# A change to a kernel

A Trainium2 kernel in raw Bass. Each change is traced through the code before it is run; then its result is given, and at the end why.

## The inputs

From the reference program:

~~~python
kernel_name = 'mk_sandwich_d1_jaxref_r4_7a4c79'
_drawn_inputs = setup_inputs
def setup_inputs(seed: int=0):
    np.random.seed(seed)
    _w = jnp.asarray
    def _L0_attn_setup():
        import jax, jax.numpy as jnp
        import numpy as np
        B, N, D = (8, 256, 256)
        H = 16
        HD = D // H
        key = jax.random.key(seed)
        ks = jax.random.split(key, 5)
        s = 0.02
        return {'x': jax.random.normal(ks[0], (B, N, D), dtype=jnp.float32), 'w_attn': jax.random.normal(ks[1], (D, 3 * D), dtype=jnp.float32) * s, 'b_attn': jnp.zeros((3 * D,), dtype=jnp.float32), 'w_proj': jax.random.normal(ks[2], (D, D), dtype=jnp.float32) * s, 'b_proj': jnp.zeros((D,), dtype=jnp.float32)}
    _L0_attn_in = _L0_attn_setup()
    def _L0_ffn_setup():
        import jax, jax.numpy as jnp
        import numpy as np
        D_IN, D_HID = (256, 1024)
        def _ternary(key, shape):
            return jax.random.randint(key, shape, -1, 2).astype(jnp.float32)
        def _tlin(x, w, s):
            return jnp.einsum('bsi,oi->bso', x, w) * s
        key = jax.random.key(seed)
        ks = jax.random.split(key, 12)
        inv = lambda fan: 1.0 / np.sqrt(fan).astype(np.float32)
        return {'x': jax.random.normal(ks[0], (4, 512, D_IN), dtype=jnp.float32), 'w1_w': _ternary(ks[1], (D_HID, D_IN)), 'w1_s': jax.random.uniform(ks[2], (D_HID,), dtype=jnp.float32) * inv(D_IN), 'w2_w': _ternary(ks[3], (D_HID, D_IN)), 'w2_s': jax.random.uniform(ks[4], (D_HID,), dtype=jnp.float32) * inv(D_IN), 'h1_w': _ternary(ks[5], (D_HID, D_HID)), 'h1_s': jax.random.uniform(ks[6], (D_HID,), dtype=jnp.float32) * inv(D_HID), 'h2_w': _ternary(ks[7], (D_HID, D_HID)), 'h2_s': jax.random.uniform(ks[8], (D_HID,), dtype=jnp.float32) * inv(D_HID), 'w3_w': _ternary(ks[9], (D_IN, D_HID)), 'w3_s': jax.random.uniform(ks[10], (D_IN,), dtype=jnp.float32) * inv(D_HID)}
    _L0_ffn_in = _L0_ffn_setup()
    _d = {'L0_attn_x': _L0_attn_in['x'], 'L0_attn_w_attn': _L0_attn_in['w_attn'], 'L0_attn_b_attn': _L0_attn_in['b_attn'], 'L0_attn_w_proj': _L0_attn_in['w_proj'], 'L0_attn_b_proj': _L0_attn_in['b_proj'], 'L0_ffn_w1_w': _L0_ffn_in['w1_w'], 'L0_ffn_w1_s': _L0_ffn_in['w1_s'], 'L0_ffn_w2_w': _L0_ffn_in['w2_w'], 'L0_ffn_w2_s': _L0_ffn_in['w2_s'], 'L0_ffn_h1_w': _L0_ffn_in['h1_w'], 'L0_ffn_h1_s': _L0_ffn_in['h1_s'], 'L0_ffn_h2_w': _L0_ffn_in['h2_w'], 'L0_ffn_h2_s': _L0_ffn_in['h2_s'], 'L0_ffn_w3_w': _L0_ffn_in['w3_w'], 'L0_ffn_w3_s': _L0_ffn_in['w3_s']}
    _x0 = _d['L0_attn_x']
    _d['L0_attn_x'] = jax.random.normal(jax.random.fold_in(jax.random.key(seed), 1), (1, 4096, 256), dtype=_x0.dtype)
    del _x0
    return _d
def setup_inputs(seed=0):
    import zlib
    import numpy as np
    out = dict(_drawn_inputs(seed))
    spreads = {'L0_attn_b_attn': (0.0, 0.1), 'L0_attn_b_proj': (0.0, 0.1)}
    factors = {}
    for name, (base, spread) in spreads.items():
        noise = np.random.default_rng([zlib.crc32(name.encode()), seed]).standard_normal(out[name].shape)
        drawn = base * np.exp(spread * noise) if base else spread * noise
        out[name] = jnp.asarray(drawn.astype(out[name].dtype))
    for name, factor in factors.items():
        out[name] = (out[name] * factor).astype(out[name].dtype)
    return out
~~~

## The kernel

This version passes the check below. Parts that the changes do not touch are left out, as marked.

~~~python
from contextlib import ExitStack
import concourse.bass as bass
from concourse import mybir
F32 = mybir.dt.float32
BF = mybir.dt.bfloat16
FR = mybir.dt.float32r
I32 = mybir.dt.int32
ALU = mybir.AluOpType
ACT = mybir.ActivationFunctionType
AX = mybir.AxisListType
T = 4096
D = 256
H = 16
HD = 16
F = 1024
CW = 512
NC = T // CW
GH = 4
NG = H // GH
SLOTS = 4
PBN = 8
LSTEP = 3
# ... lines 23 to 52 stand in the diff
        self.e = e
        self.seen = {}
    def wait_ge(self, sem, value):
        if self.seen.get(sem.name, 0) < value:
            self.e.wait_ge(sem, value)
            self.seen[sem.name] = value
def row_max_times():
    clock = [0.0]
    for u, (g, c) in enumerate(UNITS):
        for kt in range(LENGTH[u]):
# ... lines 63 to 69 left out
    due = []
# ... lines 71 to 73 left out
        low = to_clock(max(BEGIN[NC - 1] - MARGIN, BEGIN[u - 3] + 2))
# ... lines 75 to 78 left out
    due = [to_step(v) for v in due[::-1]]
    for i in range(1, len(due)):
# ... lines 81 to 92 stand in the diff
    def advance(upto):
        nonlocal chunk, called, queued, at
        said = ""
        t = min(at, upto)
        while True:
            while chunk < NC:
                first = ends[chunk - 1] if chunk else -40
                if called >= per * (t - first) / (ends[chunk] - first) and t < ends[chunk]:
                    break
                said += "c"
                called += 1
                if called == CHUNK_CALLS + (0 if chunk else AHEAD_CALLS):
                    chunk, called = chunk + 1, 0
            while queued < len(due) and due[queued] < t:
                said += "p"
                queued += 1
            if t >= upto:
                break
            t = min(t + 0.1, upto)
        at = t
        turns.append(said)
    step = 0
    for u in range(NU):
        if u and NC <= u + SLOTS - 1 < NU:
            unloaded.append(u + SLOTS - 1)
        for kt in range(LENGTH[u]):
            loads.append([])
# ... lines 120 to 143 stand in the diff
        ahead = turned(c + 1) if c + 1 < NC else iter(())
# ... lines 145 to 155 stand in the diff
    h2hi = nc.dram_tensor("h2_hi", (F, F), F32, kind="Internal").ap()
    lows = {n: nc.dram_tensor(f"low_{n}", shape, F32, kind="Internal").ap()
# ... lines 158 to 160 left out
    with ctx:
        def sb(name, shape, dt=F32):
            return ctx.enter_context(nc.sbuf_tensor(name, shape, dt))
        def sem(name):
            return ctx.enter_context(nc.semaphore(name))
        base = -(-nc.sbuf_base // 32) * 32
        sb("area", [128, 18432 + 16384 + 8192 + 8704])
        def at(name, first, n, dt=F32):
# ... lines 169 to 176 stand in the diff
        wst = at("wst", A0 + 14336 + 3072, 1024, FR)
        h2r = at("h2r", A1, 8192, FR)
# ... lines 179 to 184 left out
        accs = sb("accs", [128, 1])
        one = sb("one", [128, 1])
        flag = sb("flag", [1, 1])
# ... lines 188 to 194 stand in the diff
        stats = sb("stats", [128, 4, 6])
        mv = sb("mv", [128, 4, 2])
# ... lines 197 to 222 stand in the diff
        H1 = wres[:, 4096:12288].rearrange("p (k n) -> p k n", k=8)
        W3 = wres[:, 12288:14336].rearrange("p (k n) -> p k n", k=8)
        H2 = h2r[:, :].rearrange("p (k n) -> p k n", k=8)
        WP = tail[:, 0:512].rearrange("p (k n) -> p k n", k=2)
# ... lines 227 to 235 left out
        XX = [late3[:, 1024 * b:1024 + 1024 * b].rearrange("p (i d) -> p i d", i=4)
              for b in range(2)]
        YY = late3[:, 2048:3072].rearrange("p (i d) -> p i d", i=4)
        OT = late3[:, 3072:4096].rearrange("p (k t) -> p k t", k=2)
        ZZ = late3[:, 3072:4096].rearrange("p (i d) -> p i d", i=4)
        BP = late3[:, 4096:4352]
# ... lines 242 to 246 left out
        HA = [har[:, 4096 * i:4096 * i + 4096].rearrange("p (k t) -> p k t", k=8) for i in range(2)]
        HB = [hbr[:, 4096 * i:4096 * i + 4096].rearrange("p (k t) -> p k t", k=8) for i in range(2)]
        WL = wlr[:, :]
        s_id = sem("s_id")
        s_w = sem("s_w")
        s_c = sem("s_c")
        s_g = sem("s_g")
        s_ko = sem("s_ko")
# ... lines 255 to 257 left out
        s_vv = sem("s_vv")
        s_pw = sem("s_pw")
        s_xn = sem("s_xn")
# ... lines 261 to 271 stand in the diff
        s_kl = [sem(f"s_k{g}") for g in range(NG)]
        s_ql = [sem(f"s_q{s}") for s in range(SLOTS)]
        s_ap = sem("s_ap")
        s_mx = sem("s_mx")
        s_mt = sem("s_mt")
        s_ms = sem("s_ms")
        s_mw = [sem("s_mw0"), sem("s_mw1")]
        s_mr = [sem(f"s_mr{s}") for s in range(SLOTS)]
        s_sT = sem("s_sT")
        s_ex = sem("s_ex")
        s_pv = sem("s_pv")
# ... lines 283 to 293 left out
        s_fl = sem("s_fl")
# ... lines 295 to 344 left out
        bank_of = {}
        def tensor_program(e):
            w = Lane(e)
            ring_free = [(s_c, 4)] * len(MXB)
            taken = 0
            def take(what):
# ... lines 351 to 416 stand in the diff
                yield
                for i in range(4):
                    w.wait_ge(s_on, 2 * n + 2)
# ... lines 420 to 427 stand in the diff
                g, c = UNITS[u]
                off = 128 * max(0, kt - 4 * c)
                w.wait_ge(s_ex, 4 * step + 4)
                w.wait_ge(s_oc, u)
                w.wait_ge(s_ve, 4 * (kt // 4) + 4)
# ... lines 433 to 439 left out
            def beat(n):
                for kind in turns[n]:
                    next(chunks if kind == "c" else maxima)
# ... lines 443 to 450 left out
            step = 0
# ... lines 452 to 479 stand in the diff
                    step += 1
# ... lines 481 to 487 stand in the diff
                    next(early, None)
# ... lines 489 to 493 left out
            w.wait_ge(s_ex, NSC)
# ... lines 495 to 502 left out
            def take(what):
                nonlocal taken
                r = taken % 8
                taken += 1
                bank_of[what] = ps[:, r, :]
                if free8[r]:
                    w.wait_ge(*free8[r])
                return r, bank_of[what]
# ... lines 511 to 598 left out
        def vector_program(e):
# ... lines 600 to 622 left out
            def turned(c):
                X = INX[c % 2]
                w.wait_ge(s_x[c % 2], 16 * (c // 2 + 1))
                yield from norm_steps([X[:, i, :] for i in range(4)])
                yield
                for i in range(4):
                    w.wait_ge(s_pw, norms)
                    e.tensor_scalar(X[:, i, :], X[:, i, :], mv[:, i, 0:1], rstd[:, i:i + 1],
# ... lines 631 to 682 stand in the diff
                                yield
            def row_max(u, c, n):
                bank = bank_of["rows", u]
# ... lines 686 to 706 stand in the diff
                dn = DN0 if n == 0 else DN
                for k in range(2):
                    w.wait_ge(s_in[b], 32 * (n // 2 + 1))
                    w.wait_ge(s_dr[b], 256 * (n // 2 + 1))
                    e.tensor_tensor(OT[:, k, :], OT[:, k, :], dn[:, k, :],
                                    ALU.mult).then_inc(s_on, 1)
                    yield
                for i in range(4):
                    w.wait_ge(s_pj, 4 * n + i + 1)
# ... lines 716 to 722 stand in the diff
                yield from norm_steps([YY[:, i, :] for i in range(4)])
                for i in range(4):
                    w.wait_ge(s_pw, norms)
                    e.tensor_scalar(YY[:, i, :], YY[:, i, :], mv[:, i, 0:1], rstd[:, i:i + 1],
                                    ALU.subtract, ALU.mult).then_inc(s_yn, 1)
# ... lines 728 to 751 left out
            def beat(n):
                for kind in turns[n]:
                    next(chunks if kind == "c" else maxima)
            early = iter(())
# ... lines 756 to 769 stand in the diff
                        next(early, None)
            for _ in early:
                pass
            def two_parts(bank, dst, n, j, m):
                w.wait_ge(s_sp, 24 * n + j + 1)
                e.tensor_tensor(dst[1][:, m, :], bank, dst[0][:, m, :],
                                ALU.subtract).then_inc(s_sq, 1)
# ... lines 777 to 809 left out
            for n in range(NC):
# ... lines 811 to 838 left out
                for i in range(4):
                    w.wait_ge(s_l4, 4 * n + i + 1)
                    w.wait_ge(s_pj, 4 * min(n + 2, NC))
                    e.tensor_tensor(ZZ[:, i, :], bank_of["w3", n, i][:, 0:D], S3,
                                    ALU.mult).then_inc(s_z, 1)
# ... lines 844 to 846 left out
        def scalar_program(e):
            w = Lane(e)
# ... lines 849 to 860 stand in the diff
                    if kind == "qk":
# ... lines 862 to 875 stand in the diff
                if u >= 2:
                    w.wait_ge(s_os[u % 2], os_done(u - 2))
                e.copy(OB[:, u % 2, :], ps[:, OUB, :]).then_inc(s_oc, 1)
            def split():
                for n, name, src, res, kk, ks, js in split_tiles():
# ... lines 881 to 888 stand in the diff
                    e.copy(flat(HI) if res is None else res[:, ks, js],
# ... lines 890 to 900 left out
            def beat(n):
                for kind in turns[n]:
                    next(chunks if kind == "c" else maxima)
            step = 0
# ... lines 905 to 919 stand in the diff
                    if step > SPLIT_FROM and step % 2:
# ... lines 921 to 936 left out
            for n in range(NC):
# ... lines 938 to 957 left out
                for m in range(8):
                    w.wait_ge(s_mm, 32 * n + 25 + m)
                    bank = bank_of["h2", n, m]
                    e.activation(bank, bank, ACT.Gelu, scale=G2[:, m:m + 1]).then_inc(s_hc, 1)
# ... lines 962 to 964 left out
                if n + 1 < NC:
# ... lines 966 to 993 stand in the diff
                w.wait_ge(s_wh, n + 1)
                if n:
                    w.wait_ge(s_wd, 16 * n)
                    w.wait_ge(s_wa, n)
                e.tensor_tensor(flat(LO), flat(STG[n % 2]),
                                flat(HI) if res is None else res[:, ks, js],
                                ALU.subtract).then_inc(s_wb, 1)
            for n in range(NC, 4 * NC):
                root(n)
        def sync_program(e):
            w = Lane(e)
            def dma(dst, src):
                dst, src = (a.bitcast(F32) if a.dtype == FR else a for a in (dst, src))
                return e.dma_start(dst, src)
            dma(idf[:, :], ident).then_inc(s_id, 16)
            dma(wa, w_attn.rearrange("(k p) n -> p k n", p=128)).then_inc(s_w, 16)
            dma(ba[:, :], b_qk).then_inc(s_w, 16)
            dma(bv, b_attn[2 * D:3 * D].rearrange("(a n) -> a n", a=1)
# ... lines 1012 to 1053 stand in the diff
                    for _ in range(PIECES[u]):
# ... lines 1055 to 1068 stand in the diff
                w.wait_ge(s_oc, u + 1)
                for h in range(GH):
                    dma(oscr[16 * (GH * g + h):16 * (GH * g + h) + 16, c * CW:(c + 1) * CW],
                        OB[32 * h:32 * h + 16, u % 2, :]).then_inc(s_os[u % 2], 16)
# ... lines 1073 to 1081 stand in the diff
                    dma(dst, src).then_inc(s_wl, 16)
                dma(S3, w3_s.rearrange("(a n) -> a n", a=1).to_broadcast(
                    [128, D])).then_inc(s_wl, 16)
# ... lines 1085 to 1146 left out
            def beat(n):
                for kind in turns[n]:
                    next(chunks if kind == "c" else maxima)
            early = iter(())
            step = 0
            for u, (g, c) in enumerate(UNITS):
# ... lines 1153 to 1165 stand in the diff
                    if step > SPLIT_FROM and step % 2:
# ... lines 1167 to 1187 left out
            def dma(dst, src):
                dst, src = (a.bitcast(F32) if a.dtype == FR else a for a in (dst, src))
                return e.dma_start(dst, src)
# ... lines 1191 to 1318 left out
~~~

## The check

Each version is built for the chip and then run in the instruction-level simulator with its race detector on. The run must end, and the outputs must be finite and agree with the reference within bounds. A version can fail by a data race, a semaphore race, a deadlock, NaN or inf, wrong values, a read of memory that it has not written, or a refusal by the build. The simulator fills memory that was never written with NaN and refuses most reads of bytes that still belong to an earlier tile.

## Change 1, to the kernel above

~~~diff
--- before.py
+++ after.py
@@ -23,30 +23,28 @@
 ORDERS = [[0, 1, 2, 3, 4, 5, 6, 7], [6, 0, 7, 1, 5, 2, 4, 3],
           [3, 4, 2, 5, 1, 7, 0, 6], [7, 6, 5, 4, 3, 2, 1, 0]]
 RATE = 1.5
-LEAD = 5.0
+LEAD = 6.0
 LEAD_END = 9.0
-PIECE = 0.6
+PIECE = 1.2
 STB = [0, 1, 2]
-MXB = [3, 4, 5, 6]
+MXB = [3, 5]
 OUB = 7
 PAHEAD = 4
 MARGIN = 3
 NEG = -1.0e30
-LOWEST = -3.0e38
-ONES = 1.0019378662109375
 EPS = 1e-5
-KPART = [0, 0, 1, 0, 2, 1]
-QPART = [0, 1, 0, 2, 0, 1]
-ROWS = 96
+KPART = [0, 0, 1]
+QPART = [0, 1, 0]
+ROWS = 48
 UNITS = [(g, c) for g in range(NG) for c in ORDERS[g]]
 NU = len(UNITS)
 LENGTH = [4 * c + 4 for _, c in UNITS]
 BEGIN = [sum(LENGTH[:u]) for u in range(NU + 1)]
 STEPS = BEGIN[NU]
-PIECES = [4 * GH * (c + 1) for _, c in UNITS]
+PIECES = [2 * GH * (c + 1) for _, c in UNITS]
 PBEGIN = [sum(PIECES[:u]) for u in range(NU + 1)]
 ORDER = list(range(NC - 1, -1, -1))
-AHEAD_CALLS, CHUNK_CALLS = 14, 23
+AHEAD_CALLS, CHUNK_CALLS = 13, 11
 SPLIT_FROM = 84
 class Lane:
     def __init__(self, e):
@@ -81,12 +79,12 @@
         due[i] = max(due[i], due[i - 1])
     for u in range(NC - 1, -1, -1):
         n = LENGTH[u]
-        due = [BEGIN[u] - n - MARGIN + i / 4 for i in range(4 * n)] + due
+        due = [BEGIN[u] - n - MARGIN + i / 2 for i in range(2 * n)] + due
     return due
 def beats():
     due = row_max_times()
     ends = [-15, -10] + [2 * c * c - 2 * c - 7 - PAHEAD for c in range(2, NC)]
-    per = 60
+    per = 29
     chunk = called = queued = 0
     at = -40
     turns, loads, unloaded = [], [], []
@@ -120,24 +118,18 @@
             while unloaded and chunk == NC:
                 loads[step].append(unloaded.pop(0))
             advance(step)
-            for h in range(GH):
-                advance(step + (h + 1) / 4)
+            for p in range(2):
+                advance(step + (p + 1) / 2)
             step += 1
     return turns, loads
 def stages():
-    for n in range(8):
-        if n < 4:
-            yield "qk", n
-        if n in (4, 6):
-            yield "v", n - 4
-        if 1 <= n < 5:
-            yield "first", n - 1
-        if 2 <= n < 6:
-            yield "rest", n - 2
-        if 3 <= n < 7:
-            yield "second", n - 3
-        if 4 <= n < 8:
-            yield "third", n - 4
+    for n in range(4):
+        yield "qk", n
+        if n:
+            yield "low", n - 1
+    yield "low", 3
+    yield "v", 0
+    yield "v", 2
 def inputs(turned, projected):
     yield from turned(0)
     for c in range(NC):
@@ -145,11 +137,12 @@
         for _ in projected(c):
             yield
             next(ahead, None)
+            next(ahead, None)
         yield
 def build(nc, x, w_attn, b_attn, b_qk, w_proj, b_proj, w1t, w1_s, w2t, w2_s, h1t, h1_s, h2t, h2_s,
           w3t, w3_s, ident, out):
-    scr = nc.dram_tensor("qk_parts", (3, 2 * D, T), BF, kind="Internal").ap()
-    mscr = nc.dram_tensor("row_max", (NG * NC, 3, GH * CW), BF, kind="Internal").ap()
+    scr = nc.dram_tensor("qk_parts", (2, 2 * D, T), F32, kind="Internal").ap()
+    mscr = nc.dram_tensor("row_max", (NG * NC, 2, GH * CW), F32, kind="Internal").ap()
     oscr = nc.dram_tensor("attn_out", (D, T), F32, kind="Internal").ap()
     dscr = nc.dram_tensor("attn_den", (NC, H, CW), F32, kind="Internal").ap()
     rscr = nc.dram_tensor("attn_rec", (NC, H, CW), F32, kind="Internal").ap()
@@ -169,8 +162,9 @@
             return nc.alloc_sbuf_tensor_at(name, [128, n], dt, offset=base + 4 * first)
         A0, A1, A2, A3 = 0, 18432, 18432 + 16384, 18432 + 16384 + 8192
         r4 = at("r4", A0, 18432)
-        r1 = at("r1", A1, 16384)
-        r2 = at("r2", A2, 8192)
+        ks = at("ks", A1, 16384, FR)
+        qs = at("qs", A2, 4096, FR)
+        pb = at("pb", A2 + 4096, 4096)
         V = at("V", A3, 8704)[:, :].rearrange("p (t h d) -> p t h d", t=T // 128, h=H)
         wres = at("wres", A0, 14336, FR)
         tail = at("tail", A0 + 14336, 3072)
@@ -188,7 +182,7 @@
         idf = sb("idf", [128, 128])
         idb = sb("idb", [128, 128], BF)
         mask_k = sb("mask_k", [128, 128], BF)
-        mask_q = sb("mask_q", [128, 512], BF)
+        mask_q = sb("mask_q", [128, 128], BF)
         wa = r4[:, 14336:15872].rearrange("p (k n) -> p k n", k=2)
         ba = sb("ba", [128, 4])
         bv = r4[:, 15872:16128]
@@ -197,26 +191,23 @@
         ve = sb("ve", [128, 4])
         rstd = sb("rstd", [128, 4])
         half = sb("half", [128, 4])
-        mp = sb("mp", [128, 2, 16, NC])
+        mp = sb("mp", [128, 2, GH, 4, NC])
         mm = sb("mm", [128, 16])
-        m1 = sb("m1", [16, 3, 128], BF)
-        mr = sb("mr", [16, 128])
+        m1 = sb("m1", [16, 2, 128], FR)
         ps = ctx.enter_context(nc.psum_tensor("ps", [128, 8, 512], F32))
-        KS = r1[:, :].bitcast(BF).rearrange("p (b h t) -> p b h t", b=2, h=GH)
-        QS = r2[:, 0:4096].bitcast(BF).rearrange("p (s h t) -> p s h t", s=SLOTS, h=GH)
-        PB = r2[:, 4096:8192].rearrange("p (n t) -> p n t", n=PBN)
+        KS = ks[:, :].rearrange("p (b h t) -> p b h t", b=2, h=2)
+        QS = qs[:, :].rearrange("p (s h t) -> p s h t", s=SLOTS, h=2)
+        PB = pb[:, :].rearrange("p (n t) -> p n t", n=PBN)
         def cut(b):
-            v = r4[:, 7168 * b:7168 * b + 7168]
+            v = r4[:, 7168 * b:7168 * b + 2048]
             return (v[:, 0:1024].rearrange("p (i d) -> p i d", i=4),
                     v[:, 1024:2048].rearrange("p (k t) -> p k t", k=2),
-                    v[:, 2048:4096].rearrange("p (f t) -> p f t", f=4),
-                    [v[:, 4096 + 1024 * i:5120 + 1024 * i].bitcast(BF)
-                     .rearrange("p (f t) -> p f t", f=4) for i in range(3)])
+                    at(f"parts{b}", A0 + 7168 * b + 2048, 4096, FR)[:, :].rearrange(
+                        "p (i f t) -> p i f t", i=2, f=4))
         bufs = [cut(0), cut(1)]
         INX = [b[0] for b in bufs]
         INT = [b[1] for b in bufs]
-        T0 = [b[2] for b in bufs]
-        TP = [b[3] for b in bufs]
+        TP = [b[2] for b in bufs]
         OB = tail[:, 2048:3072].rearrange("p (b t) -> p b t", b=2)
         W1 = wres[:, 0:2048].rearrange("p (k n) -> p k n", k=2)
         W2 = wres[:, 2048:4096].rearrange("p (k n) -> p k n", k=2)
@@ -261,11 +252,8 @@
         s_tr = sem("s_tr")
         s_xt = sem("s_xt")
         s_qk = sem("s_qk")
-        s_t0 = sem("s_t0")
-        s_p1 = sem("s_p1")
-        s_p2 = sem("s_p2")
-        s_p3 = sem("s_p3")
-        s_p4 = sem("s_p4")
+        s_hi = sem("s_hi")
+        s_lo = sem("s_lo")
         s_v = sem("s_v")
         s_ve = sem("s_ve")
         s_scr = [sem("s_scr0"), sem("s_scr1")]
@@ -351,66 +339,78 @@
                 nonlocal taken
                 r = taken % len(MXB)
                 taken += 1
-                bank_of[what] = ps[:, MXB[r], :]
+                bank_of[what] = ps[:, MXB[r]:MXB[r] + 2, :]
                 w.wait_ge(*ring_free[r])
                 return r, bank_of[what]
             def turned(c):
                 for _ in range(12):
                     yield
+                w.wait_ge(s_id, 16)
+                w.wait_ge(s_xn, 4 * c + 4)
+                r, bank = take(("turn", c))
                 for k in range(2):
-                    w.wait_ge(s_id, 16)
-                    w.wait_ge(s_xn, 4 * c + 4)
-                    r, bank = take(("turn", c, k))
                     for i in range(4):
-                        e.transpose(bank[:, 128 * i:128 * i + 128],
-                                    INX[c % 2][:, i, 128 * k:128 * k + 128],
-                                    idf[:, :]).then_inc(s_tr, 1)
-                    ring_free[r] = (s_xt, 2 * c + k + 1)
-                    yield
+                        mm_ = e.transpose(bank[:, k, 128 * i:128 * i + 128],
+                                          INX[c % 2][:, i, 128 * k:128 * k + 128], idf[:, :])
+                mm_.then_inc(s_tr, 1)
+                ring_free[r] = (s_xt, c + 1)
+                yield
             def projected(c):
                 for kind, f in stages():
                     if kind == "qk":
-                        w.wait_ge(s_xt, 2 * c + 2)
+                        w.wait_ge(s_xt, c + 1)
                         w.wait_ge(s_w, 48)
-                        r, bank = take(("qk", c, f))
+                        if f % 2 == 0:
+                            r, bank = take(("qk", c, f // 2))
+                            ring_free[r] = (s_lo, 4 * c + f + 2)
                         for k in range(2):
-                            mm_ = e.matmul(bank, wa[:, k, 128 * f:128 * f + 128],
+                            mm_ = e.matmul(bank[:, f % 2, :], wa[:, k, 128 * f:128 * f + 128],
                                            INT[c % 2][:, k, :], start=(k == 0), stop=(k == 1))
                         mm_.then_inc(s_qk, 1)
-                        ring_free[r] = (s_t0, 4 * c + f + 1)
                     if kind == "v":
-                        r, bank = take(("v", c, f))
+                        if f == 0:
+                            r, bank = take(("v", c))
+                            ring_free[r] = (s_ve, 4 * c + 4)
                         for i in (f, f + 1):
-                            o = bank[:, 256 * (i % 2):256 * (i % 2) + 256]
+                            o = bank[:, i // 2, 256 * (i % 2):256 * (i % 2) + 256]
                             for k in range(2):
                                 mm_ = e.matmul(o, INT[c % 2][:, k, 128 * i:128 * i + 128],
                                                wa[:, k, 2 * D:3 * D], start=(k == 0),
                                                stop=(k == 1))
                             mm_.then_inc(s_v, 1)
-                        ring_free[r] = (s_ve, 4 * c + f + 2)
                     yield
             def pieces():
                 n = 0
                 for u, (g, c) in enumerate(UNITS):
-                    for h in range(GH):
+                    for p in range(2):
                         for qt in range(4):
                             for k in range(c + 1):
                                 wide = CW if k < c else 128 * (qt + 1)
                                 w.wait_ge(s_ql[u % SLOTS], 96 * (u // SLOTS + 1))
                                 w.wait_ge(s_kl[g], 96 * (k + 1))
                                 r, bank = take(("piece", n))
-                                e.matmul(bank[:, 0:wide],
-                                         QS[0:ROWS, u % SLOTS, h, 128 * qt:128 * qt + 128],
-                                         KS[0:ROWS, g % 2, h, CW * k:CW * k + wide], start=True,
-                                         stop=True).then_inc(s_ap, 1)
+                                for j in range(2):
+                                    rows = slice(64 * j, 64 * j + ROWS)
+                                    mm_ = e.matmul(
+                                        bank[:, j, 0:wide],
+                                        QS[rows, u % SLOTS, p, 128 * qt:128 * qt + 128],
+                                        KS[rows, g % 2, p, CW * k:CW * k + wide], start=True,
+                                        stop=k < c, tile_position=(64 * j, 0))
+                                if k == c:
+                                    w.wait_ge(s_c, 3)
+                                    w.wait_ge(s_g, 2)
+                                    for j in range(2):
+                                        mm_ = e.matmul(bank[:, j, wide - 128:wide], idb[:, :],
+                                                       mask_q[:, :], start=False, stop=True)
+                                mm_.then_inc(s_ap, 1)
                                 n += 1
                                 ring_free[r] = (s_mx, n)
                                 if n == PBEGIN[u + 1]:
                                     r, bank = take(("rows", u))
-                                    w.wait_ge(s_ms, 5 * u + 1)
-                                    e.transpose(bank[0:16, 0:128], mm[:, :],
+                                    w.wait_ge(s_ms, 3 * u + 1)
+                                    e.transpose(bank[0:16, 0, 0:128], mm[:, :],
                                                 idf[:, :]).then_inc(s_mt, 1)
-                                    ring_free[r] = (s_ms, 5 * u + 3)
+                                    ring_free[r] = (s_ms, 3 * u + 3)
                                 yield
             def front_a(n, take):
                 yield
@@ -420,8 +420,8 @@
                     w.wait_ge(s_wl, 96)
                     r, bank = take(("proj", n, i))
                     for k in range(2):
-                        mm_ = e.matmul(bank[:, 0:D], OT[:, k, 128 * i:128 * i + 128], WP[:, k, :],
-                                       start=(k == 0), stop=(k == 1))
+                        mm_ = e.matmul(bank[:, 0, 0:D], OT[:, k, 128 * i:128 * i + 128],
+                                       WP[:, k, :], start=(k == 0), stop=(k == 1))
                     mm_.then_inc(s_pj, 1)
                     yield r, (s_y, 4 * n + i + 1)
             def values(step, u, kt):
@@ -452,28 +452,30 @@
             late = None
             for u, (g, c) in enumerate(UNITS):
                 for kt in range(LENGTH[u]):
-                    beat(5 * step)
+                    beat(3 * step)
                     off = 128 * max(0, kt - 4 * c)
-                    for h in range(GH):
-                        n = 4 * step + h
-                        bank = ps[:, STB[n % len(STB)], :]
-                        w.wait_ge(s_ex, n + 1 - len(STB)) if n >= len(STB) else None
-                        w.wait_ge(s_mr[u % SLOTS], 16 * (u // SLOTS + 1))
+                    for p in range(2):
+                        w.wait_ge(s_mr[u % SLOTS], 32 * (u // SLOTS + 1))
                         w.wait_ge(s_ql[u % SLOTS], 96 * (u // SLOTS + 1))
                         w.wait_ge(s_kl[g], 96 * (kt // 4 + 1))
-                        w.wait_ge(s_g, 6)
-                        if g % 2:
-                            w.wait_ge(s_ko, 1)
-                        mm_ = e.matmul(bank[:, off:CW],
-                                       KS[0:ROWS + 3, g % 2, h, 128 * kt:128 * kt + 128],
-                                       QS[0:ROWS + 3, u % SLOTS, h, off:CW], start=True,
-                                       stop=kt < 4 * c)
+                        n = 4 * step + 2 * p
+                        for j in range(2):
+                            rows = slice(64 * j, 64 * j + ROWS + 2)
+                            if n + j >= len(STB):
+                                w.wait_ge(s_ex, n + j + 1 - len(STB))
+                            mm_ = e.matmul(ps[:, STB[(n + j) % len(STB)], off:CW],
+                                           KS[rows, g % 2, p, 128 * kt:128 * kt + 128],
+                                           QS[rows, u % SLOTS, p, off:CW], start=True,
+                                           stop=kt < 4 * c, tile_position=(64 * j, 0))
+                            if kt < 4 * c:
+                                mm_.then_inc(s_sT, 1)
                         if kt >= 4 * c:
                             w.wait_ge(s_c, 3)
-                            mm_ = e.matmul(bank[:, off:off + 128], idb[:, :], mask_k[:, :],
-                                           start=False, stop=True)
-                        mm_.then_inc(s_sT, 1)
-                        beat(5 * step + h + 1)
+                            w.wait_ge(s_g, 4)
+                            for j in range(2):
+                                e.matmul(ps[:, STB[(n + j) % len(STB)], off:off + 128], idb[:, :],
+                                         mask_k[:, :], start=False, stop=True).then_inc(s_sT, 1)
+                        beat(3 * step + p + 1)
                     if late is not None:
                         values(*late)
                     late = (step, u, kt)
@@ -481,7 +483,7 @@
                     if u == NU - 4 and kt == 0:
                         w.wait_ge(s_fl, 1)
                         r, bank = take("flag")
-                        e.matmul(bank[0:1, 0:1], accs[:, :], one[:, :], start=True,
+                        e.matmul(bank[0:1, 0, 0:1], accs[:, :], one[:, :], start=True,
                                  stop=True).then_inc(s_fl, 1)
                         ring_free[r] = (s_fl, 3)
                         early = early_front()
@@ -631,52 +633,37 @@
                                     ALU.subtract, ALU.mult).then_inc(s_xn, 1)
                     yield
                 yield
-                yield
             def projected(c):
                 b = c % 2
                 for kind, f in stages():
                     if kind == "v":
                         for i in (f, f + 1):
-                            w.wait_ge(s_v, 4 * c + f + 2)
+                            w.wait_ge(s_v, 4 * c + i + 1)
                             w.wait_ge(s_w, 48)
-                            w.wait_ge(s_g, 6)
+                            w.wait_ge(s_g, 7)
                             e.tensor_tensor(
                                 V[:, 4 * c + i, :, 0:HD],
-                                bank_of["v", c, f][:, 256 * (i % 2):256 * (i % 2) + 256].rearrange(
-                                    "p (h d) -> p h d", h=H),
+                                bank_of["v", c][:, i // 2, 256 * (i % 2):256 * (i % 2) + 256]
+                                .rearrange("p (h d) -> p h d", h=H),
                                 bv.rearrange("p (h d) -> p h d", h=H), ALU.add).then_inc(s_ve, 1)
-                    if kind == "rest":
-                        w.wait_ge(s_p1, 4 * c + f + 1)
-                        e.tensor_tensor(T0[b][:, f, :], T0[b][:, f, :], TP[b][0][:, f, :],
-                                        ALU.subtract).then_inc(s_p2, 1)
-                    if kind == "second":
-                        w.wait_ge(s_p2, 4 * c + f + 1)
-                        e.tensor_copy(TP[b][1][:, f, :], T0[b][:, f, :]).then_inc(s_p3, 1)
-                    if kind == "third":
-                        w.wait_ge(s_p3, 4 * c + f + 1)
-                        e.tensor_tensor(TP[b][2][:, f, :], T0[b][:, f, :], TP[b][1][:, f, :],
-                                        ALU.subtract).then_inc(s_p4, 1)
+                    if kind == "low":
+                        w.wait_ge(s_hi, 4 * c + f + 1)
+                        e.scalar_tensor_tensor(
+                            out=TP[b][:, 1, f, :], in0=bank_of["qk", c, f // 2][:, f % 2, :],
+                            scalar=ba[:, f:f + 1], in1=TP[b][:, 0, f, :].bitcast(F32), op0=ALU.add,
+                            op1=ALU.subtract).then_inc(s_lo, 1)
                     yield
             def pieces():
                 n = 0
                 for u, (g, c) in enumerate(UNITS):
-                    for h in range(GH):
+                    for p in range(2):
                         for qt in range(4):
                             for k in range(c + 1):
                                 wide = CW if k < c else 128 * (qt + 1)
-                                bank = bank_of["piece", n]
-                                dst = mp[:, u % 2, 4 * h + qt, k:k + 1]
                                 w.wait_ge(s_ap, n + 1)
-                                if k < c:
-                                    e.tensor_reduce(dst, bank[:, 0:wide], AX.X,
-                                                    ALU.max).then_inc(s_mx, 1)
-                                else:
-                                    w.wait_ge(s_g, 2)
-                                    if n:
-                                        w.wait_ge(s_mx, n)
-                                    e.tensor_tensor_reduce(
-                                        bank[:, 0:wide], bank[:, 0:wide], mask_q[:, 512 - wide:512],
-                                        1.0, LOWEST, ALU.add, ALU.max, dst).then_inc(s_mx, 1)
+                                e.tensor_reduce(mp[:, u % 2, 2 * p:2 * p + 2, qt, k],
+                                                bank_of["piece", n][:, :, 0:wide], AX.X,
+                                                ALU.max).then_inc(s_mx, 1)
                                 n += 1
                                 if n == PBEGIN[u + 1]:
                                     row_max(u, c, n)
@@ -686,21 +673,17 @@
                 w.wait_ge(s_mx, n)
                 if u:
                     w.wait_ge(s_mt, u)
-                e.tensor_reduce(mm[:, :], mp[:, u % 2, :, 0:c + 1], AX.X, ALU.max).then_inc(s_ms, 1)
+                e.tensor_reduce(mm[:, :], mp[:, u % 2, :, :, 0:c + 1], AX.X,
+                                ALU.max).then_inc(s_ms, 1)
                 w.wait_ge(s_mt, u + 1)
                 if u:
                     w.wait_ge(s_mw[(u - 1) % 2], 16 * ((u - 1) // 2 + 1))
-                e.tensor_scalar(m1[:, 0, :], bank[0:16, 0:128], -1.0, None,
+                e.tensor_scalar(m1[:, 0, :], bank[0:16, 0, 0:128], -1.0, None,
                                 ALU.mult).then_inc(s_ms, 1)
-                w.wait_ge(s_ms, 5 * u + 2)
-                e.scalar_tensor_tensor(out=mr[:, :], in0=bank[0:16, 0:128], scalar=-1.0,
-                                       in1=m1[:, 0, :], op0=ALU.mult,
+                w.wait_ge(s_ms, 3 * u + 2)
+                e.scalar_tensor_tensor(out=m1[:, 1, :], in0=bank[0:16, 0, 0:128], scalar=-1.0,
+                                       in1=m1[:, 0, :].bitcast(F32), op0=ALU.mult,
                                        op1=ALU.subtract).then_inc(s_ms, 1)
-                w.wait_ge(s_ms, 5 * u + 3)
-                e.tensor_copy(m1[:, 1, :], mr[:, :]).then_inc(s_ms, 1)
-                w.wait_ge(s_ms, 5 * u + 4)
-                e.tensor_tensor(m1[:, 2, :], mr[:, :], m1[:, 1, :],
-                                ALU.subtract).then_inc(s_ms, 1)
             def front_a(n):
                 b = n % 2
                 X = XX[b]
@@ -716,7 +699,8 @@
                     w.wait_ge(s_bp, 16)
                     if n:
                         w.wait_ge(s_t3, 2 * n)
-                    e.tensor_tensor(YY[:, i, :], bank_of["proj", n, i][:, 0:D], BP,
+                    bank = bank_of["proj", n, i]
+                    e.tensor_tensor(YY[:, i, :], bank[:, 0, 0:D] if n == 0 else bank[:, 0:D], BP,
                                     ALU.add).then_inc(s_y, 1)
                     yield
                 w.wait_ge(s_y, 4 * n + 4)
@@ -756,14 +740,14 @@
             step = 0
             for u in range(NU):
                 for kt in range(LENGTH[u]):
-                    for j in range(5):
-                        beat(5 * step + j)
+                    for j in range(3):
+                        beat(3 * step + j)
                     step += 1
                     if u == NU - 4 and kt == 0:
                         w.wait_ge(s_wa, NS)
                         e.tensor_reduce(accs[:, :], acc[:, :], AX.X, ALU.add).then_inc(s_fl, 1)
                         w.wait_ge(s_fl, 2)
-                        e.tensor_copy(flag[:, :], bank_of["flag"][0:1, 0:1]).then_inc(s_fl, 1)
+                        e.tensor_copy(flag[:, :], bank_of["flag"][0:1, 0, 0:1]).then_inc(s_fl, 1)
                         early = early_front()
                     next(early, None)
                     if u > NU - 4:
@@ -849,12 +833,11 @@
             def turned(c):
                 for _ in range(12):
                     yield
-                for k in range(2):
-                    w.wait_ge(s_tr, 8 * c + 4 * k + 4)
-                    if c >= 2:
-                        w.wait_ge(s_v, 4 * (c - 2) + 4)
-                    e.copy(INT[c % 2][:, k, :], bank_of["turn", c, k]).then_inc(s_xt, 1)
-                    yield
+                w.wait_ge(s_tr, c + 1)
+                if c >= 2:
+                    w.wait_ge(s_v, 4 * (c - 2) + 4)
+                e.copy(INT[c % 2], bank_of["turn", c]).then_inc(s_xt, 1)
+                yield
             def projected(c):
                 b = c % 2
                 for kind, f in stages():
@@ -862,14 +845,9 @@
                         w.wait_ge(s_qk, 4 * c + f + 1)
                         w.wait_ge(s_w, 48)
                         if c >= 2:
-                            w.wait_ge(s_p4, 4 * (c - 2) + 4)
-                        e.activation(T0[b][:, f, :], bank_of["qk", c, f], ACT.Identity,
-                                     bias=ba[:, f:f + 1]).then_inc(s_t0, 1)
-                    if kind == "first":
-                        w.wait_ge(s_t0, 4 * c + f + 1)
-                        if c >= 2:
-                            w.wait_ge(s_scr[b], 48 * (c // 2))
-                        e.copy(TP[b][0][:, f, :], T0[b][:, f, :]).then_inc(s_p1, 1)
+                            w.wait_ge(s_scr[b], 32 * (c // 2))
+                        e.activation(TP[b][:, 0, f, :], bank_of["qk", c, f // 2][:, f % 2, :],
+                                     ACT.Identity, bias=ba[:, f:f + 1]).then_inc(s_hi, 1)
                     yield
             def flush(u, steps):
                 w.wait_ge(s_pv, steps)
@@ -881,8 +859,8 @@
                     flat = lambda a: a.rearrange("p (k n) -> p k n", k=kk)
                     yield
                     w.wait_ge(s_wx[n % 2], 16 * (n // 2 + 1))
-                    w.wait_ge(s_scr[0], 192)
-                    w.wait_ge(s_scr[1], 192)
+                    w.wait_ge(s_scr[0], 128)
+                    w.wait_ge(s_scr[1], 128)
                     w.wait_ge(s_v, 32)
                     if res is None and n > H2_TILES[0]:
                         w.wait_ge(s_we, 16 * (n - H2_TILES[0]))
@@ -905,15 +883,16 @@
             for u, (g, c) in enumerate(UNITS):
                 for kt in range(LENGTH[u]):
                     off = 128 * max(0, kt - 4 * c)
-                    beat(5 * step)
-                    for h in range(GH):
-                        n = 4 * step + h
-                        w.wait_ge(s_sT, n + 1)
-                        if step >= 2:
-                            w.wait_ge(s_pv, step - 1)
-                        e.activation(PB[:, n % PBN, off:CW], ps[:, STB[n % len(STB)], off:CW],
-                                     ACT.Exp, scale=HD ** -0.5).then_inc(s_ex, 1)
-                        beat(5 * step + h + 1)
+                    beat(3 * step)
+                    for p in range(2):
+                        for h in (2 * p, 2 * p + 1):
+                            n = 4 * step + h
+                            w.wait_ge(s_sT, n + 1)
+                            if step >= 2:
+                                w.wait_ge(s_pv, step - 1)
+                            e.activation(PB[:, n % PBN, off:CW], ps[:, STB[n % len(STB)], off:CW],
+                                         ACT.Exp, scale=HD ** -0.5).then_inc(s_ex, 1)
+                        beat(3 * step + p + 1)
                     if kt == 0 and u:
                         flush(u - 1, step)
                     step += 1
@@ -966,28 +945,37 @@
                     front_b(n + 1)
         def gpsimd_program(e):
             w = Lane(e)
+            def root(n):
+                w.wait_ge(s_vv, n + 1)
+                e.tensor_tensor(rstd[:, :], ve[:, :], half[:, :], ALU.pow).then_inc(s_pw, 1)
             e.memset(mask_q[:, :], 0.0).then_inc(s_g, 1)
             w.wait_ge(s_g, 1)
-            e.affine_select(out=mask_q[:, 384:512], in_=mask_q[:, 384:512], compare_op=ALU.is_ge,
-                            fill=NEG, base=0, pattern=[[-1, 128]],
-                            channel_multiplier=1).then_inc(s_g, 1)
-            w.wait_ge(s_g, 2)
+            e.affine_select(out=mask_q[:, :], in_=mask_q[:, :], compare_op=ALU.is_ge, fill=NEG,
+                            base=0, pattern=[[-1, 128]], channel_multiplier=1).then_inc(s_g, 1)
             e.memset(mask_k[:, :], 0.0).then_inc(s_g, 1)
             w.wait_ge(s_g, 3)
             e.affine_select(out=mask_k[:, :], in_=mask_k[:, :], compare_op=ALU.is_ge, fill=NEG,
                             base=0, pattern=[[1, 128]], channel_multiplier=-1).then_inc(s_g, 1)
-            w.wait_ge(s_g, 4)
-            e.memset(r1[ROWS:ROWS + 3, 0:8192], ONES).then_inc(s_g, 1)
-            w.wait_ge(s_g, 5)
+            for n, rows in enumerate((slice(32, 64), slice(96, 128))):
+                w.wait_ge(s_g, 4 + n)
+                e.memset(KS[rows, 0, :, 0:CW].bitcast(F32), 1.0).then_inc(s_g, 1)
+            w.wait_ge(s_g, 6)
             e.memset(V[:, :, :, HD:HD + 1], 1.0).then_inc(s_g, 1)
-            w.wait_ge(s_g, 6)
-            e.memset(r1[ROWS:ROWS + 3, 8192:16384], ONES).then_inc(s_ko, 1)
+            w.wait_ge(s_c, 1)
+            w.wait_ge(s_g, 7)
+            root(0)
+            w.wait_ge(s_pw, 1)
+            for n, rows in enumerate((slice(32, 64), slice(96, 128))):
+                w.wait_ge(s_g, 7 + n)
+                e.memset(KS[rows, 0, :, CW:T].bitcast(F32), 1.0).then_inc(s_g, 1)
+            w.wait_ge(s_g, 9)
+            root(1)
+            w.wait_ge(s_pw, 2)
+            e.memset(KS[32:64, 1, :, :].bitcast(F32), 1.0).then_inc(s_ko, 1)
             w.wait_ge(s_ko, 1)
-            w.wait_ge(s_c, 1)
-            def root(n):
-                w.wait_ge(s_vv, n + 1)
-                e.tensor_tensor(rstd[:, :], ve[:, :], half[:, :], ALU.pow).then_inc(s_pw, 1)
-            for n in range(NC):
+            e.memset(KS[96:128, 1, :, :].bitcast(F32), 1.0).then_inc(s_ko, 1)
+            w.wait_ge(s_ko, 2)
+            for n in range(2, NC):
                 root(n)
             for n, name, src, res, kk, ks, js in split_tiles():
                 flat = lambda a: a.rearrange("p (k n) -> p k n", k=kk)
@@ -1012,42 +1000,52 @@
                 .to_broadcast([128, D])).then_inc(s_w, 16)
             def load_x(c):
                 if c >= 2:
-                    w.wait_ge(s_tr, 8 * (c - 2) + 8)
+                    w.wait_ge(s_tr, c - 1)
                 dma(INX[c % 2], x[c * CW:(c + 1) * CW, :].rearrange(
                     "(i p) d -> p i d", p=128)).then_inc(s_x[c % 2], 16)
             def load_k(g, c):
-                w.wait_ge(s_scr[c % 2], 48 * (c // 2 + 1))
+                w.wait_ge(s_scr[c % 2], 32 * (c // 2 + 1))
+                if g == 0:
+                    w.wait_ge(s_g, 9 if c else 6)
+                if g == 1:
+                    w.wait_ge(s_ko, 2)
                 if g >= 2:
                     w.wait_ge(s_sT, st_done(NC * (g - 1) - 1))
-                for i in range(6):
-                    dma(KS[16 * i:16 * i + 16, g % 2, :, c * CW:(c + 1) * CW],
-                        scr[KPART[i], D + 64 * g:D + 64 * g + 64, c * CW:(c + 1) * CW].rearrange(
-                            "(h d) t -> d h t", d=HD)).then_inc(s_kl[g], 16)
+                for j in range(2):
+                    for i in range(3):
+                        first = 64 * j + 16 * i
+                        dma(KS[first:first + 16, g % 2, :, c * CW:(c + 1) * CW],
+                            scr[KPART[i], D + 64 * g:D + 64 * g + 64, c * CW:(c + 1) * CW]
+                            .rearrange("(h j d) t -> j d h t", j=2, d=HD)[j]).then_inc(s_kl[g], 16)
             def load_q(u):
                 g, c = UNITS[u]
-                w.wait_ge(s_scr[c % 2], 48 * (c // 2 + 1))
+                w.wait_ge(s_scr[c % 2], 32 * (c // 2 + 1))
                 if u >= SLOTS:
                     w.wait_ge(s_sT, st_done(u - SLOTS))
-                for i in range(6):
-                    dma(QS[16 * i:16 * i + 16, u % SLOTS, :, :],
-                        scr[QPART[i], 64 * g:64 * g + 64, c * CW:(c + 1) * CW].rearrange(
-                            "(h d) t -> d h t", d=HD)).then_inc(s_ql[u % SLOTS], 16)
+                for j in range(2):
+                    for i in range(3):
+                        first = 64 * j + 16 * i
+                        dma(QS[first:first + 16, u % SLOTS, :, :],
+                            scr[QPART[i], 64 * g:64 * g + 64, c * CW:(c + 1) * CW].rearrange(
+                                "(h j d) t -> j d h t", j=2, d=HD)[j]).then_inc(
+                                    s_ql[u % SLOTS], 16)
             def turned(c):
                 for _ in range(13):
                     yield
-                yield
                 if c + 2 < NC:
                     load_x(c + 2)
             def projected(c):
                 for kind, f in stages():
                     yield
-                w.wait_ge(s_p4, 4 * c + 4)
-                for i in range(3):
+                w.wait_ge(s_lo, 4 * c + 4)
+                for i in range(2):
                     dma(scr[i].rearrange("(f p) t -> p f t", p=128)[:, :, c * CW:(c + 1) * CW],
-                        TP[c % 2][i]).then_inc(s_scr[c % 2], 16)
+                        TP[c % 2][:, i, :, :]).then_inc(s_scr[c % 2], 16)
                 load_k(0, c)
                 load_q(c)
-                load_k(1, c)
+                for n in range(c - 2, c + 1 if c == NC - 1 else c - 1):
+                    if n >= 0:
+                        load_k(1, n)
             def pieces():
                 n = 0
                 for u, (g, c) in enumerate(UNITS):
@@ -1055,14 +1053,16 @@
                         n += 1
                         if n == PBEGIN[u + 1]:
                             s = u % SLOTS
-                            w.wait_ge(s_ms, 5 * u + 5)
+                            w.wait_ge(s_ms, 3 * u + 3)
                             dma(mscr[u].rearrange("i (p q) -> p i q", q=128),
                                 m1[:, :, :]).then_inc(s_mw[u % 2], 16)
                             w.wait_ge(s_mw[u % 2], 16 * (u // 2 + 1))
                             if u >= SLOTS:
                                 w.wait_ge(s_sT, st_done(u - SLOTS))
-                            dma(QS[ROWS:ROWS + 3, s, :, :].rearrange("i h t -> i (h t)"),
-                                mscr[u]).then_inc(s_mr[s], 16)
+                            for j in range(2):
+                                dma(QS[64 * j + ROWS:64 * j + ROWS + 2, s, :, :],
+                                    mscr[u].rearrange("i (h j t) -> j i h t", j=2, t=CW)[j]
+                                    ).then_inc(s_mr[s], 16)
                         yield
             def flush(u):
                 g, c = UNITS[u]
@@ -1073,9 +1073,9 @@
                     dma(dscr[c, GH * g + h:GH * g + h + 1, :],
                         OB[32 * h + 16:32 * h + 17, u % 2, :]).then_inc(s_os[u % 2], 16)
             def split():
-                w.wait_ge(s_scr[0], 192)
-                w.wait_ge(s_scr[1], 192)
-                w.wait_ge(s_tr, 64)
+                w.wait_ge(s_scr[0], 128)
+                w.wait_ge(s_scr[1], 128)
+                w.wait_ge(s_tr, 8)
                 w.wait_ge(s_v, 32)
                 dma(WP, w_proj.rearrange("(k p) n -> p k n", p=128)).then_inc(s_wl, 16)
                 for dst, src in ((S1, w1_s), (S2, w2_s), (G1, h1_s), (G2, h2_s)):
@@ -1153,13 +1153,13 @@
                 for kt in range(LENGTH[u]):
                     for q in q_loads[step]:
                         load_q(q)
-                    beat(5 * step)
+                    beat(3 * step)
                     ahead = u // NC + 1
                     k = step - BEGIN[NC * (ahead - 1)]
                     if 2 <= ahead < NG and k % 8 == 0 and k < 8 * NC:
                         load_k(ahead, k // 8)
-                    for j in range(1, 5):
-                        beat(5 * step + j)
+                    for j in range(1, 3):
+                        beat(3 * step + j)
                     if kt == 0 and u:
                         flush(u - 1)
                     step += 1
~~~

### Trace

1. Hunks in order.
- Constants: `MXB = [3, 5]`, KPART/QPART of three, `ROWS = 48`, halved PIECES, AHEAD/CHUNK calls 13/11.
- `beats`, `stages`, `inputs`: three beats per step, new stage list, two `next(ahead, None)`.
- DRAM: `scr`, `mscr` become F32 with two parts.
- SBUF: `ks`, `qs`, `pb`, `parts{b}`, `mask_q`, `mp`, `m1`; `mr` and `T0` go.
- Semaphores: `s_hi`, `s_lo` replace `s_t0` and `s_p1` to `s_p4`.
- Tensor program: two-bank ring, `turned`, `projected`, `pieces`, `front_a`, scores, flag.
- Vector: V adds, `low`, `pieces`, `row_max`, `front_a`.
- Scalar: copies, exponentials. GpSimd: masks, ones, early `root`. Sync: loads, stores, row maxima.

2. Beat counts. `stages()` yields qk0, qk1, low0, qk2, low1, qk3, low2, low3, v0, v2: ten. With the last yield of `inputs` that is 11, equal to `CHUNK_CALLS`. Tensor and scalar `turned` yield 12+1 = 13, equal to `AHEAD_CALLS`; sync yields 13. Twenty `next(ahead)` calls cover 13 yields and the exhausting call. Pieces: 2·4·(c+1) = `2 * GH * (c + 1)`. These agree.

3. SBUF sizes. `ks` takes 16384 words at A1. `qs` takes 4096 at A2 and `pb` 4096 after it, filling 8192. `parts{b}` takes 7168b+2048 up to 7168b+6144, inside its 7168-word buffer and below `wa` at 14336. No overlap.

4. Ring during input. Chunk 0: turn0 on r0, qk pair 0 on r1, qk pair 1 on r0 after `s_xt` 1. The 13th `next(ahead)` falls after stage 7, so turn1 takes r1 after `s_lo` 2 and v takes r0 after `s_lo` 4. The vector engine posts the fourth `s_lo` at stage 8, needing only scalar qk3 from stage 6. Chunk 1's qk then waits `s_xt` 2, posted by scalar for turn1. No cycle appears here.

5. Ones rows. Key rows 48 and 49 and their twins at 112 and 113 come from memsets on partitions 32:64 and 96:128. Key loads write 32:48 and 96:112 over them, so order matters. `w.wait_ge(s_g, 9 if c else 6)` covers group 0: increments 5 and 6 are columns 0:CW, and 8 and 9 are the rest. `w.wait_ge(s_ko, 2)` covers group 1. Later groups reload only the 48 data rows. The memsets wait on `s_vv` 1 and 2, which do not depend on key loads in the printed lines. Closed.

6. Head order and maxima. `"(h j d) t -> j d h t"` gives head 2p+j. Piece bank j reduces into `mp[:, u % 2, 2 * p:2 * p + 2, qt, k]`, the same head. `m1` row 4h+qt goes to `mscr` at 512h+128qt, and the reload splits `(h j t)`, again 2h+j. Two 16-increments make `s_mr` reach 32 per use, as awaited. `row_max` posts three `s_ms`, matching `3 * u + 3`.

7. Score matmuls. At step 0, n = 0 and 2; j uses banks 0,1 then 2,0. The row tiles start at 0 and 64 and write separate banks. The wait `s_ex >= n+j-2` needs only exponentials whose scores were already posted, also on a diagonal step, where the masks post both increments late. The mask matmul is over 128 rows, so it shares row groups with both tiles. Closed.

8. V stage. Does the vector read a bank still being written? Tensor: `o = bank[:, i // 2, 256 * (i % 2):...]`, so i = 0 and 1 share one bank. Each i posts `mm_.then_inc(s_v, 1)`. Vector: `w.wait_ge(s_v, 4 * c + i + 1)`. At c = 0, i = 0 it proceeds at `s_v` 1 while the matmul for i = 1 may be writing the other half of that bank. `s_w` and `s_g` do not order this. The Trainium skill's PSUM page says a TensorE write beside a VectorE read of one bank and quadrant collides even at disjoint columns. The removed wait, `4 * c + f + 2`, covered both halves. This is a possible bank conflict, reached only when the program runs.

9. `front_a` on the tensor engine. What rank has `bank`? The line is `mm_ = e.matmul(bank[:, 0, 0:D], ...)` with no condition on n. The attention-time `take` returns `ps[:, MXB[r]:MXB[r] + 2, :]`, three dimensions, so n = 0 is good. After the attention loop, `take` is redefined and unchanged by the diff: `bank_of[what] = ps[:, r, :]`, where an integer index leaves [128, 512], two dimensions. `front_a(n, take)` receives its allocator as an argument.

10. Does n > 0 reach the second allocator? The vector side says so: `bank[:, 0, 0:D] if n == 0 else bank[:, 0:D]` reads `bank_of["proj", n, i]`, filled under that key by tensor `front_a`. The tail also waits `s_pj` up to `4 * min(n + 2, NC)`, while `s_pj` is incremented in the printed code only in `front_a`. The tensor tail's call is left out, so its exact form is unseen. If the tail calls it with the printed allocator, n = 1, i = 0 evaluates `bank[:, 0, 0:D]` on a two-dimensional view: three indices for two dimensions. That is an indexing error while the kernel is built. Were the tail's banks three-dimensional, vector's `bank[:, 0:D]` would instead be the wrong view. If this `front_a` also serves the tail, the two sides cannot both fit n > 0.

11. Remaining operands. `e.copy(INT[c % 2], bank_of["turn", c])` has two dimensions of 2 by 512 on each side. `bank_of["flag"][0:1, 0, 0:1]` uses the first allocator, so three indices fit. `row_max` uses three indices on a ring bank, also right. The reduction of `[128, 4, 4, c+1]` into `mm` has 16 outputs, equal in count though grouped differently; the Trainium skill does not say whether the builder objects.

12. Weighing. Two faults stand: the too-deep index in tensor `front_a` for later chunks, and the halved V wait. The index error is met while instructions are being generated, on every schedule and before any simulation, so it ranks first. The V bank conflict would be next, as a race. The forecast is a build that stops; the residual doubt is the unprinted tail call.

Verdict before the run: the build refuses it (chance of passing: 7 in 100).

### Result

The version failed with a data race.

~~~text
PsumBankConflict: PSUM bank conflict (core 0): DVE READ(ps) and the earlier PE WRITE(ps) both use PSUM bank 3, partitions 0-31, and nothing orders them: the earlier instruction is PE instruction #28 and engine DVE is only synchronized with PE instructions through #26.
Prior Instruction I-103 :  PE Matmult out=[dt.float32@ps_set+1792:[[4096, 128], [1, 256]]] in=[dt.float32@r4_49_set+15616:[[18432, 128], [1, 256]], dt.float32@r4_49_set+1664:[[18432, 128], [1, 128]]] start_tensor_calc=False stop_tensor_calc=True tile_size=(128, 128) tile_position=(0, 0)  update:S[s_v]++1
Current Instruction I-23112 : DVE TensorTensor wait:S[s_g]>=7 out=[dt.float32@V_53_set:[[8704, 128], [17, 16], [1, 16]]] in=[dt.float32@ps_set+1536:[[4096, 128], [1, 256]], dt.float32@r4_49_set+15872:[[18432, 128], [1, 256]]] op=AluOpType.add  update:S[s_ve]++1
~~~

## Trying a fix

Step 8 found this fault: PE instruction #28 is the i = 1 projection, at column 256 of bank 3, while the DVE add reads column 0, ordered only through #26. The repair here restores `4 * c + f + 2`. Step 9's index is mended too, matching vector `front_a`, although the build evidently accepted it.

~~~diff
--- before.py
+++ after.py
@@ -421,5 +421,6 @@
                     r, bank = take(("proj", n, i))
                     for k in range(2):
-                        mm_ = e.matmul(bank[:, 0, 0:D], OT[:, k, 128 * i:128 * i + 128],
+                        mm_ = e.matmul(bank[:, 0, 0:D] if n == 0 else bank[:, 0:D],
+                                       OT[:, k, 128 * i:128 * i + 128],
                                        WP[:, k, :], start=(k == 0), stop=(k == 1))
                     mm_.then_inc(s_pj, 1)
@@ -639,5 +640,5 @@
                     if kind == "v":
                         for i in (f, f + 1):
-                            w.wait_ge(s_v, 4 * c + i + 1)
+                            w.wait_ge(s_v, 4 * c + f + 2)
                             w.wait_ge(s_w, 48)
                             w.wait_ge(s_g, 7)
~~~

Each V stage fills exactly one bank with two projections, so waiting for both leaves no TensorE write beside the vector read. TensorE posts both counts in one stage without needing `s_ve` between them, so no cycle arises. The `front_a` condition would restore the earlier two-dimensional view for later chunks, if the left-out tail calls this `front_a`. The remaining risk is a fault later in the run, especially where left-out tail lines hand over PSUM banks; a pass is still the likelier outcome. Chance of passing: 77 in 100.

The patched version deadlocked.

~~~text
DeadlockException: Deadlock detected!
simulate(): machine quiescent with 59 timeline(s) still parked — deadlock:
  core 0 I-180: parked on DeviceAcquire { device: Engine { engine: PE, component: WAIT_STAGE }, role: OTHER, parts: DeviceParts { mask: 65535, mode: 0 } }
  core 0 I-180: parked on SemWait { wait: SyncWait { sync_type: semaphore, id: 116, ant_name: Some("s_lo"), wait_mode: sem_ge_imm, wait_value: Some(14), wait_reg: None }, receive_overhead_ns: 29 }
  core 0 I-181: parked on DeviceAcquire { device: Engine { engine: PE, component: WAIT_STAGE }, role: OTHER, parts: DeviceParts { mask: 65535, mode: 0 } }
  core 0 I-182: parked on DeviceAcquire { device: Engine { engine: PE, component: WAIT_STAGE }, role: OTHER, parts: DeviceParts { mask: 65535, mode: 0 } }
[cut]
~~~

### A second try, on top of the first

The first try's race no longer shows; a deadlock now does. The message is cut, but PE waits for `s_lo` 14, which is `4 * c + f + 2` for c = 3, f = 0. With `per = 29`, chunk 3's calls lie about 0.28 apart from -7, among pieces 0.5 apart. So qk0 takes one slot, piece 0 the other, and piece 1 asks for the first before low1 has come. The vector engine waits for piece 1's `s_ap` ahead of low1: a cycle. `MXB = [3, 5]` with slots held until `s_lo` or `s_ve` set it off; v0 and v2 have the same exposure. Pieces must stay out of a chunk's calls. `per = 0` issues each chunk's calls together at its `ends`, four steps or more ahead of its own pieces except for chunks 0 and 1, at -15 and -10 against -7.

~~~diff
--- before.py
+++ after.py
@@ -85,5 +85,5 @@
     due = row_max_times()
     ends = [-15, -10] + [2 * c * c - 2 * c - 7 - PAHEAD for c in range(2, NC)]
-    per = 29
+    per = 0
     chunk = called = queued = 0
     at = -40
~~~

Inside a whole chunk, the turn slot needs low1 and the v slot low3 (low1 in chunk 7, which has no turn), both earlier on the vector engine; pieces afterwards wait only for finished calls. Call counts are unchanged. Chunks 4 to 7 now come at 13, 29, 49 and 73, still before their pieces at 17, 33, 53 and 77, and `load_q` needs only units already scored. The risk is left-out normalisation yields or tail lines whose bank handling has not yet been reached. Chance of passing: 66 in 100.

The patched version passed the check.

The passing run confirms that neither fault stops the check; the patched version was not run on a chip. It cures both, giving up the spreading of each chunk's calls among the pieces. The `front_a` condition guessed at the left-out tail call, and no run tested it alone. "except for chunks 0 and 1" is wrong: -15 is eight ahead of -7. Nor "must" pieces stay out: releasing slots within a stage would also serve.

## Why change 1 failed

The race: the Trainium skill's PSUM page counts bank and quadrant, not bytes, so a TensorE write and a VectorE read at disjoint columns need an order between them. Before the change, `w.wait_ge(s_v, 4 * c + f + 2)` supplied it by covering both matmuls of the stage. A chip would be harmed if the two accesses overlap in time; that page reports `PSUM_COLLISION` and mostly wrong data for colliding reads.

The deadlock was a second fault behind it. The printed part of its message shows only TensorE's wait for `s_lo` 14; VectorE's half of the cycle is read from the code. A ring slot must not wait for a release that the consumer reaches only after work which the producer has still to issue. Before the change a qk slot was released by scalar's `s_t0` and a v slot by `s_ve` at `4 * c + f + 2`, each within the stage that took it, so pieces between the stages could do no harm. A chip would stop there too, because the cycle lies in the program order and the semaphore waits, not in the timing.

The trace in hindsight. Step 8 found the race, with its bank, its wait and the removed `4 * c + f + 2`, but called it possible, and step 12 ranked it second. A checker that asks whether anything orders the two accesses reports it whatever the timing, and step 8 had already shown that nothing does.

Step 4 closed the ring too early. It followed the input stages alone, with no pieces between them, and wrote "No cycle appears here." Step 2 counted the calls but not where `per` and `due` place them. Placing chunk 3's calls among the first pieces would have shown at least two pieces between qk0 and low1.

Steps 9, 10 and 12 made a build error from `bank[:, 0, 0:D]` for n > 0 the leading forecast, although the tail's call was unseen. Every version run was built and reached the simulator, so that error did not occur. The first version was built with the old index, so no call of this `front_a` met a two-dimensional view.

To carry over. When a wait on TensorE is narrowed from a pair of matmuls to one, check whether the other still writes the same PSUM bank and quadrant, since disjoint columns do not help. When ring slots become fewer and are held across stages, trace the ring with all its users interleaved, as the schedule places them. Give an unordered bank access full weight over an error that depends on an unprinted call.
